# A change to a kernel

A Trainium2 kernel in raw Bass. Each change is traced through the code before it is run; then its result is given, and at the end why.

## The inputs

The reference program's inputs, by name, type and shape:

~~~text
L0_attn_x: float32 [4, 512, 256]
L0_attn_wq: float32 [256, 256]
L0_attn_wk: float32 [64, 256]
L0_attn_wv: float32 [64, 256]
L0_attn_wo: float32 [256, 256]
L0_ffn_SU_ug: float32 [256]
L0_ffn_SU_dp: float32 [1024]
L0_ffn_Wscale_ug: float32 [2048]
L0_ffn_Wscale_dp: float32 [256]
L0_ffn_W_up: float32 [1024, 256]
L0_ffn_W_gate: float32 [1024, 256]
L0_ffn_W_down: float32 [256, 1024]
L1_attn_weight_qkv: float32 [768, 256]
L1_attn_weight_out: float32 [256, 256]
L1_ffn_gate_weight: float32 [64, 256]
L1_ffn_e_score_correction_bias: float32 [64]
L1_ffn_gate_proj: float32 [64, 176, 256]
L1_ffn_up_proj: float32 [64, 176, 256]
L1_ffn_down_proj: float32 [64, 256, 176]
~~~

## The kernel

This version passes the check below. Parts that the changes do not touch are left out, as marked.

~~~python
import numpy as np
from contextlib import ExitStack
import concourse.bass as bass
from concourse import mybir
F32 = mybir.dt.float32
BF16 = mybir.dt.bfloat16
FP16 = mybir.dt.float16
U32 = mybir.dt.uint32
I32 = mybir.dt.int32
ALU = mybir.AluOpType
ACT = mybir.ActivationFunctionType
AX = mybir.AxisListType
P = 128
B, T, D = 4, 512, 256
TOK = B * T
NT = TOK // P
TPB = T // P
KD = D // P
EPS = 1e-5
H0, HKV, HD = 32, 8, 8
REP = H0 // HKV
QK = H0 * HD + HKV * HD
QKV = QK + HKV * HD
SCALE0 = HD ** -0.5
NP_ = 3
NC_ = NP_ * NP_
SROWS = 96
MROW = NC_ * HD
VW = 32
# ... lines 30 to 33 left out
NE, TOPK, NG, TOPG = 64, 8, 8, 4
EPG = NE // NG
INTER1 = 176
HI1 = INTER1 // 2
RSCALE = 2.5
NBLK = (TOK * TOPK + NE * P) // P
BPN = 48
assert NBLK == TPB * BPN
NLOAD = NBLK + 4
ROW = D + NE
SCRATCH = {
# ... lines 45 to 50 left out
def sbuf(ctx, nc, name, shape, dt=F32):
    return ctx.enter_context(nc.sbuf_tensor(name, shape, dt))
def psum(ctx, nc, name, shape, dt=F32):
    return ctx.enter_context(nc.psum_tensor(name, shape, dt))
def sems(ctx, nc, *names):
    return [ctx.enter_context(nc.semaphore(n)) for n in names]
def prime(eng, *semaphores):
    for s in semaphores:
        eng.sem_inc(s, 1)
def apart(eng, sem):
    eng.sem_inc(sem, 1)
class Chain:
    def __init__(self, eng, sem):
        self.eng, self.sem, self.base, self.n = eng, sem, 0, 0
    def did(self, ins):
        ins.then_inc(self.sem, 1)
        self.n += 1
    def last(self):
        self.eng.wait_ge(self.sem, self.base + self.n)
    def step(self, ins):
        self.did(ins)
        self.last()
    def enter(self, i, per):
        self.start = self.n
        self.base = i * per
    def leave(self, count, per):
        assert self.n - self.start == per, (self.n - self.start, per)
        self.base, self.n = 0, self.start + count * per
def layer0(nc, t, x_sb, yn):
    ctx = ExitStack()
    with ctx:
        HEADS = B * H0 // REP * REP
        STEPS = HEADS // HKV
        LAG, END = 12, HEADS + 12 + 5
        EARLY, OWN = TPB + 1, TPB
        FFN0 = 1
        HALF = T // 2
        NQ, NV, NX = 3, 3, 3
        STEPS_R, NS_ = 7, NP_ * 2 + 2
        RQ = MROW + NP_
        ident = sbuf(ctx, nc, "a_ident", [P, P])
        identb = sbuf(ctx, nc, "a_identb", [P, P], BF16)
        causal = sbuf(ctx, nc, "a_causal", [P, P], BF16)
        mask = sbuf(ctx, nc, "a_mask", [P, T])
        w_qkv = sbuf(ctx, nc, "a_w_qkv", [P, KD, QKV])
        rope = sbuf(ctx, nc, "a_rope", [P, TPB, 2, HD])
        w_gu = sbuf(ctx, nc, "a_w_gu", [P, KD, 2, INTER0])
        w_down = sbuf(ctx, nc, "a_w_down", [P, NI0, D])
        scales = sbuf(ctx, nc, "a_scales", [P, KD + 3 * NI0])
        warm = sbuf(ctx, nc, "a_warm", [P, 1])
        half_g = sbuf(ctx, nc, "a_half_g", [P, NI0])
        half_gu = sbuf(ctx, nc, "a_half_gu", [P, NI0])
        stats = sbuf(ctx, nc, "a_stats", [P, NT, 6])
        mv = sbuf(ctx, nc, "a_mv", [P, NT, 2])
        var = sbuf(ctx, nc, "a_var", [P, NT])
        std = sbuf(ctx, nc, "a_std", [P, NT])
        rstd = sbuf(ctx, nc, "a_rstd", [P, NT])
        xnT = sbuf(ctx, nc, "a_xnT", [P, NX, KD, HALF])
# ... lines 109 to 117 left out
        qT = sbuf(ctx, nc, "a_qT", [RQ, NQ, HKV, T], BF16)
        kT = sbuf(ctx, nc, "a_kT", [RQ, 2, HKV, T], BF16)
# ... lines 120 to 124 left out
        probs = sbuf(ctx, nc, "a_probs", [P, HKV, 1280])
# ... lines 126 to 132 left out
        ws_dp = spare[:, 8576:8832]
        su_ug, su_dp = scales[:, 0:KD], scales[:, KD:KD + NI0]
        ws_ug = scales[:, KD + NI0:KD + 3 * NI0].rearrange("p (m i) -> p m i", m=2)
        ps_s = psum(ctx, nc, "a_ps_s", [P, 2, 512])
        ps_e = psum(ctx, nc, "a_ps_e", [P, 2, 512])
        ps_y = psum(ctx, nc, "a_ps_y", [P, 512])
        ps_t = psum(ctx, nc, "a_ps_t", [P, TPB, P])
        ps_f = psum(ctx, nc, "a_ps_f", [P, 512])
        ps_r = psum(ctx, nc, "a_ps_r", [P, 512])
        ps_parts = ps_r[:, :].bitcast(BF16).rearrange("p (m c) -> p m c", c=P)
        ps_h = (ps_f[:, :], ps_t[:, :, :].rearrange("p a c -> p (a c)"))
        (id_in, const_in, mask_in, ones_in, had_in, wgu_in, wd_in, wqkv_in, scale_in, dve_step, pool_step,
         had_ready, had_copied, down_had, down_copied, w_ready, v_clear, var_ready, std_ready, rstd_ready,
         xn_dve, xn_pool, xT_ready, xT_copied, qkv_ready, qkv_copied, parts_dve, parts_pool,
         partsT_ready, staged, gu_ready, th_ready, g_ready, h_ready, down_ready, added,
         max_ready, max_done, mT_ready, neg_ready, m_rested, m_split, m_in, st_ready, exp_done, pv_done,
         y_copied, yT_ready, den_ready, norm_done, rot_dve, rot_pool, half_ready, warm_set, pad_set) = sems(
            ctx, nc, *("a_" + s for s in (
                "id_in const_in mask_in ones_in had_in wgu_in wd_in wqkv_in scale_in dve_step pool_step "
                "had_ready had_copied down_had down_copied w_ready v_clear var_ready std_ready rstd_ready "
                "xn_dve xn_pool xT_ready xT_copied qkv_ready qkv_copied parts_dve parts_pool "
                "partsT_ready staged gu_ready th_ready g_ready h_ready down_ready added "
                "max_ready max_done mT_ready neg_ready m_rested m_split m_in st_ready exp_done pv_done "
                "y_copied yT_ready den_ready norm_done rot_dve rot_pool half_ready warm_set pad_set").split()))
        x_in = sems(ctx, nc, *(f"a_x_in{b}" for b in range(B)))
        q_loaded = sems(ctx, nc, *(f"a_q_loaded{i}" for i in range(NQ)))
        stored = sems(ctx, nc, "a_stored0", "a_stored1")
        k_loaded = sems(ctx, nc, "a_k_loaded0", "a_k_loaded1")
        block = ctx.enter_context(nc.Block())
        UNITS = [[(0, 0)], [(3, 0), (1, P)], [(2, 0)]]
        UCOL = [0, 512, 1024, 1280]
        MUNITS = [[(3, 0)], [(2, 0), (0, 3 * P)], [(1, 0)]]
        def ffn_at(s):
            n, c = divmod(s - FFN0, 16)
            return (n, c) if 0 <= n < 2 * B and c < 12 else (None, None)
        def front_at(s, c):
            f = s // 8 + EARLY
            return f if s >= 0 and s % 8 == c and f < NT else None
        def parts_at(s):
            f = (s - 2) // 8 + EARLY - 1
            return f if s % 8 == 2 and f < NT else None
        def group_at(s, c):
            n = s - LAG - 4 - c
            return n // 4 if n >= 0 and n % 4 == 0 and n < HEADS else None
        def part_rows(b, h0, h1):
            return t["qk_parts"][b].rearrange("m p s -> (m p) s")[h0 * NP_ * HD:h1 * NP_ * HD]
        def load_k(eng, b):
            if b >= 2:
                eng.wait_ge(st_ready, (b - 1) * 32 * 3)
            for j in range(NP_):
                for i in range(NP_):
                    r = (j * NP_ + i) * HD
                    eng.dma_start(kT[r:r + HD, b % 2],
                                  part_rows(b, H0, H0 + HKV).rearrange("(h j d) s -> j d h s", j=NP_, d=HD)[j])\
                       .then_inc(k_loaded[b % 2], 16)
        @block.sync
        def _(sp):
            def load_x(b):
                sp.dma_start(x_sb[:, TPB * b:TPB * (b + 1), :],
                             t["x"][T * b:T * (b + 1), :].rearrange("(i p) d -> p i d", p=P))\
                  .then_inc(x_in[b], 16)
# ... lines 194 to 202 left out
            for r in range(2):
                sp.dma_start(kT[MROW:RQ, r], t["ones"].to_broadcast([NP_, HKV, T])).then_inc(ones_in, 16)
            def store(f):
                sp.wait_ge(staged, f + 1)
                sp.dma_start(t["qk_parts"][f // TPB, :, :, f % TPB * P:(f % TPB + 1) * P]
                             .rearrange("m p s -> p m s"), stage[:, f % 2]).then_inc(stored[f % 2], 16)
            def load_q(n):
                b, h = divmod(n, REP)
                if n >= NQ:
                    sp.wait_ge(st_ready, (n - NQ + 1) * HKV * 3)
                for j in range(NP_):
                    r = j * NP_ * HD
                    sp.dma_start(qT[r:r + NP_ * HD, n % NQ],
                                 part_rows(b, 0, H0).rearrange("(g h x) s -> h x g s", h=REP, x=NP_ * HD)[h])\
                      .then_inc(q_loaded[n % NQ], 16)
            def load_maximum(n):
                sp.wait_ge(m_split, (n + 1) * NP_)
                for p in range(NP_):
                    sp.dma_start(qT[MROW + p:MROW + p + 1, n % NQ].rearrange("p g s -> p (g s)"),
                                 m_parts[:, n % 2, p, :]).then_inc(m_in, 16)
            for f in range(TPB):
                store(f)
# ... lines 225 to 240 left out
        def rotated(f):
            return (rot_dve, f * STEPS_R + 3) if f < OWN else (rot_pool, (f - OWN) * STEPS_R + 3)
# ... lines 243 to 267 left out
        def normalize_x(E, f, done):
            E.tensor_scalar(yn[:, f, :], x_sb[:, f, :], mv[:, f, 0:1], rstd[:, f:f + 1],
                            ALU.subtract, ALU.mult).then_inc(done, 1)
        @block.gpsimd
        def _(pool):
# ... lines 273 to 276 left out
            def split(n):
                pool.wait_ge(neg_ready, n + 1)
                if n >= 2:
                    pool.wait_ge(m_in, (n - 1) * NP_ * 16)
                mp = m_parts[:, n % 2]
                nc.gpsimd.tensor_copy(mp[:, 0, :], negmaxT[:, :]).then_inc(m_split, 1)
                pool.wait_ge(m_split, n * NP_ + 1)
                nc.gpsimd.tensor_tensor(m_rest[:, :], negmaxT[:, :], mp[:, 0, :], ALU.subtract)\
                  .then_inc(m_rested, 1)
                pool.wait_ge(m_rested, n + 1)
                nc.gpsimd.tensor_copy(mp[:, 1, :], m_rest[:, :]).then_inc(m_split, 1)
                pool.wait_ge(m_split, n * NP_ + 2)
                nc.gpsimd.tensor_tensor(mp[:, 2, :], m_rest[:, :], mp[:, 1, :], ALU.subtract)\
                  .then_inc(m_split, 1)
            pool.wait_ge(rstd_ready, 2)
            normalize_x(nc.gpsimd, TPB, xn_pool)
# ... lines 293 to 296 left out
            for n in range(STEPS + 1):
                f = n + EARLY
                if n:
                    split(n - 1)
                if f + 1 < NT:
                    normalize_x(nc.gpsimd, f + 1, xn_pool)
                if f < NT:
                    rotate(pool, nc.gpsimd, f, rot_pool, parts_pool)
        @block.scalar
        def _(act):
            act.dma_start(x_sb[:, 0:TPB, :], t["x"][0:T, :].rearrange("(i p) d -> p i d", p=P)).then_inc(x_in[0], 16)
            act.dma_start(ident[:, :], t["ident"]).then_inc(id_in, 16)
            act.dma_start(w_qkv[:, :, :], t["w_qkv0T"].rearrange("(k p) i -> p k i", p=P)).then_inc(wqkv_in, 16)
            act.dma_start(rope[:, :, :, :], t["rope"]).then_inc(const_in, 16)
            act.dma_start(identb[:, :], t["identb"]).then_inc(const_in, 16)
            act.dma_start(causal[:, :], t["causal"]).then_inc(const_in, 16)
            act.dma_start(scales[:, :], t["scales"]).then_inc(scale_in, 16)
            act.dma_start(ws_dp, t["ws_dp"]).then_inc(scale_in, 16)
            act.wait_ge(warm_set, 1)
            nc.scalar.activation(warm[:, :], warm[:, :], ACT.Sqrt).then_inc(warm_set, 1)
            def copy_xT(f):
                act.wait_ge(xT_ready, f + 1)
                n = f // 2
                if n >= NX:
                    act.wait_ge(gu_ready, (n - NX + 1) * NI0)
                ps = ps_s[:, f % 2, 0:D] if f < EARLY else ps_r[:, 0:D]
                nc.scalar.activation(xnT[:, n % NX, :, f % 2 * P:(f % 2 + 1) * P],
                                     ps.rearrange("p (k c) -> p k c", k=KD), ACT.Copy).then_inc(xT_copied, 1)
            def copy_qkv(f):
                act.wait_ge(qkv_ready, f + 1)
                if f >= 2:
                    act.wait_ge(*rotated(f - 2))
                if f // TPB >= NV:
                    act.wait_ge(pv_done, (f // TPB - NV + 1) * 8)
                ps = ps_e[:, f % 2, :] if f < EARLY else ps_r[:, :]
                nc.scalar.activation(qk[:, f % 2, :], ps[:, 0:QK], ACT.Copy).then_inc(qkv_copied, 1)
                nc.scalar.activation(v_pad[:, f % (NV * TPB), :, 0:HD],
                                     ps[:, QK:QKV].rearrange("p (g d) -> p g d", d=HD),
                                     ACT.Copy).then_inc(qkv_copied, 1)
            def copy_parts(f):
                act.wait_ge(partsT_ready, f + 1)
                if f >= 2:
                    act.wait_ge(stored[f % 2], f // 2 * 16)
                nc.scalar.activation(stage[:, f % 2], ps_parts, ACT.Copy).then_inc(staged, 1)
            def root(b0, b1, n):
                act.wait_ge(var_ready, n)
                nc.scalar.activation(std[:, b0 * TPB:b1 * TPB], var[:, b0 * TPB:b1 * TPB], ACT.Sqrt)\
                   .then_inc(std_ready, 1)
            def copy_down(c):
                act.wait_ge(down_had, c + 1)
                nc.scalar.activation(wd_a[:, 2 * c:2 * c + 2, :],
                                     ps_h[c % 2].rearrange("p (j d) -> p j d", d=D),
                                     ACT.Copy).then_inc(down_copied, 1)
# ... lines 350 to 374 left out
            def tanh(n, i):
                act.wait_ge(gu_ready, n * NI0 + i + 1)
                if n * NI0 + i >= 2:
                    act.wait_ge(h_ready, n * NI0 + i - 1)
                nc.scalar.activation(th[:, i % 2, :], ps_f[:, 0:HALF], ACT.Tanh,
                                     scale=half_g[:, i:i + 1]).then_inc(th_ready, 1)
            act.wait_ge(half_ready, 1)
            for s in range(END):
# ... lines 383 to 386 left out
                if y is not None:
                    act.wait_ge(pv_done, y + 1)
                    if y:
                        act.wait_ge(yT_ready, y)
                    nc.scalar.activation(y_raw[:, :], ps_y[:, :], ACT.Copy).then_inc(y_copied, 1)
                i = s - LAG
                if 0 <= i < HEADS:
                    if i >= 8:
                        act.wait_ge(pv_done, i // 4 - 1)
                    elif i == 0:
                        act.wait_ge(w_ready, 2)
                    for u in range(3):
                        act.wait_ge(st_ready, i * 3 + u + 1)
                        w = UCOL[u + 1] - UCOL[u]
                        nc.scalar.activation(probs[:, i % HKV, UCOL[u]:UCOL[u + 1]],
                                             ps_e[:, (i * 3 + u) % 2, 0:w],
                                             ACT.Exp, scale=SCALE0).then_inc(exp_done, 1)
                f = front_at(s, 1)
                if f is not None:
# ... lines 406 to 413 left out
        def _(dve):
            V = nc.vector
            ch = Chain(dve, dve_step)
            def statistics(b0, b1):
                for f in range(b0 * TPB, b1 * TPB):
                    if f % TPB == 0:
                        dve.wait_ge(x_in[f // TPB], 16)
                    ch.did(V.bn_stats(stats[:, f, :], x_sb[:, f, :]))
                ch.last()
                for f in range(b0 * TPB, b1 * TPB):
                    ch.did(V.bn_aggr(mv[:, f, :], stats[:, f, :]))
                ch.last()
                s = slice(b0 * TPB, b1 * TPB)
                V.tensor_scalar(var[:, s], mv[:, s, 1], EPS, None, ALU.add).then_inc(var_ready, 1)
            def invert(b0, b1, n):
                s = slice(b0 * TPB, b1 * TPB)
                dve.wait_ge(std_ready, n)
                V.reciprocal(rstd[:, s], std[:, s]).then_inc(rstd_ready, 1)
                dve.wait_ge(rstd_ready, n)
# ... lines 433 to 437 left out
            statistics(1, 2)
            dve.wait_ge(const_in, 48)
            rotate(dve, V, 0, rot_dve, parts_dve)
            invert(1, 2, 2)
# ... lines 442 to 451 left out
            def down_piece(n):
                if n == 0:
                    dve.wait_ge(down_copied, 4)
                if n < 6:
                    h, src, dst = 1 << n // 2, (wd_a, wd_raw, wd_a)[n // 2], (wd_raw, wd_a, wd_raw)[n // 2]
                    a = src.rearrange("p (u r h) d -> p u r (h d)", r=2, h=h)
                    o = dst.rearrange("p (u r h) d -> p u r (h d)", r=2, h=h)
                    ch.step(V.tensor_tensor(o[:, :, n % 2, :], a[:, :, 0, :], a[:, :, 1, :],
                                            ALU.subtract if n % 2 else ALU.add))
                elif n < 8:
                    s = slice((n - 6) * 4, (n - 5) * 4)
                    ch.step(V.tensor_tensor(wd_raw[:, s, :], wd_raw[:, s, :],
                                            su_dp[:, s].rearrange("p (j a) -> p j a", a=1)
                                            .to_broadcast([P, 4, D]), ALU.mult))
                else:
                    s = slice((n - 8) * 4, (n - 7) * 4)
                    V.tensor_tensor(w_down[:, s, :], wd_raw[:, s, :],
                                    ws_dp.rearrange("p (a d) -> p a d", a=1).to_broadcast([P, 4, D]),
                                    ALU.mult).then_inc(w_ready, 1)
            def max_unit(i, u):
                n = i * 3 + u
                dve.wait_ge(max_ready, n + 1)
                if n >= 2:
                    dve.wait_ge(max_done, n - 1)
                for q, c in MUNITS[u]:
                    w = (q + 1) * P
                    ins = V.tensor_tensor_reduce(masked[:, n % 2, c:c + w], ps_s[:, n % 2, c:c + w],
                                                 mask[:, T - w:T], 1.0, -3e38, ALU.add, ALU.max,
                                                 headmax[:, i // HKV % 2, i % HKV, q:q + 1])
                ins.then_inc(max_done, 1)
            def normalize(y):
                dve.wait_ge(yT_ready, y + 1)
                y4 = ps_t[:, :, :].rearrange("p a (j c) -> p a j c", c=VW)
                V.reciprocal(rden[:, :, :], y4[:, :, :, HD]).then_inc(den_ready, 1)
                dve.wait_ge(den_ready, y + 1)
                n, G = divmod(y, 2)
                b, h = divmod(n, REP)
                o = yn[:, b * TPB:(b + 1) * TPB, :].rearrange("p a (G j r d) -> p a G j r d", G=2, j=4, r=REP)
                V.tensor_tensor(o[:, :, G, :, h, :], y4[:, :, :, 0:HD],
                                rden[:, :, :].rearrange("p a (j c) -> p a j c", c=1)
                                .to_broadcast([P, TPB, 4, HD]), ALU.mult).then_inc(norm_done, 1)
            def gate(n, i):
                dve.wait_ge(th_ready, n * NI0 + i + 1)
                V.scalar_tensor_tensor(th[:, i % 2, :], th[:, i % 2, :], 1.0, ps_f[:, 0:HALF],
                                       ALU.add, ALU.mult).then_inc(g_ready, 1)
                if n and i == 0:
                    dve.wait_ge(down_ready, n * 2)
                dve.wait_ge(g_ready, n * NI0 + i + 1)
                V.scalar_tensor_tensor(hT[:, i, :], ps_f[:, HALF:2 * HALF], half_gu[:, i:i + 1],
                                       th[:, i % 2, :], ALU.mult, ALU.mult).then_inc(h_ready, 1)
            def add(n, i):
                f = n * 2 + i
                dve.wait_ge(down_ready, f + 1)
                V.tensor_tensor(x_sb[:, f, :], x_sb[:, f, :], ps_f[:, 0:D], ALU.add).then_inc(added, 1)
            for s in range(END):
# ... lines 507 to 509 left out
                if s % HKV == 1 and s > HKV and s // HKV <= STEPS:
                    n = s // HKV - 1
                    dve.wait_ge(mT_ready, n + 1)
                    if n:
                        dve.wait_ge(m_split, n * NP_)
                    V.tensor_scalar(negmaxT[:, :], ps_t[0:HKV * TPB, 0, :], -1.0, None, ALU.mult)\
                     .then_inc(neg_ready, 1)
                if s < HEADS:
                    max_unit(s, 0)
                n, c = ffn_at(s - 1)
                if n is not None:
                    if c < NI0:
                        gate(n, c)
                    elif c % 2:
                        add(n, (c - NI0) // 2)
                if s < HEADS:
                    max_unit(s, 1)
                    max_unit(s, 2)
                for n in range(*((0, 2), (2, 4))[s] if s < 2 else (s + 2, min(s + 3, 10))):
                    down_piece(n)
        @block.tensor
        def _(pe):
            def transpose_x(f):
                if f < OWN:
                    pe.wait_ge(xn_dve, f + 1)
                else:
                    pe.wait_ge(xn_pool, f - OWN + 1)
                if f < EARLY:
                    if f >= 2:
                        pe.wait_ge(xT_copied, f - 1)
                else:
                    if f >= 6:
                        pe.wait_ge(qkv_copied, f * 2)
                    pe.wait_ge(staged, min(f - 1, TPB))
                ps = ps_s[:, f % 2, :] if f < EARLY else ps_r[:, :]
                for k in range(KD):
# ... lines 546 to 548 left out
            def project(f):
                pe.wait_ge(xT_copied, f + 1)
                if f < EARLY:
                    if f >= 2:
                        pe.wait_ge(qkv_copied, (f - 1) * 2)
                else:
                    pe.wait_ge(staged, f)
                ps = ps_e[:, f % 2, :] if f < EARLY else ps_r[:, :]
                for k in range(KD):
                    ins = nc.tensor.matmul(ps[:, 0:QKV], xnT[:, f // 2 % NX, k, f % 2 * P:(f % 2 + 1) * P],
                                           w_qkv[:, k, :], start=(k == 0), stop=(k == KD - 1))
                ins.then_inc(qkv_ready, 1)
            def parts_T(f):
                if f < OWN:
                    pe.wait_ge(parts_dve, f + 1)
                else:
                    pe.wait_ge(parts_pool, f - OWN + 1)
                if f >= TPB:
                    pe.wait_ge(xT_copied, min(f + 2, NT))
                if f:
                    pe.wait_ge(staged, f)
                for m in range(NS_):
                    ins = nc.tensor.transpose(ps_parts[:, m, :], parts[:, f % 2, m * P:(m + 1) * P], identb[:, :])
                ins.then_inc(partsT_ready, 1)
# ... lines 573 to 587 left out
            pe.wait_ge(wgu_in, 32)
            pe.wait_ge(const_in, 48)
            for c in range(8):
                m, w, h = c // 4, c // 2 % 2, c % 2
# ... lines 592 to 605 left out
            def max_scores(i, u):
                n, g = divmod(i, HKV)
                b = n // REP
                if g == 0 and u == 0:
                    pe.wait_ge(q_loaded[n % NQ], (n // NQ + 1) * NP_ * 16)
                    if n % REP == 0:
                        pe.wait_ge(k_loaded[b % 2], (b // 2 + 1) * 9 * 16)
                x = i * 3 + u
                if x >= 2:
                    pe.wait_ge(max_done, x - 1)
                else:
                    pe.wait_ge(xT_copied, EARLY)
                for a, c in MUNITS[u]:
                    ins = nc.tensor.matmul(ps_s[:, x % 2, c:c + (a + 1) * P],
                                           qT[0:MROW, n % NQ, g, a * P:(a + 1) * P],
                                           kT[0:MROW, b % 2, g, 0:(a + 1) * P], start=True, stop=True,
                                           skip_group_check=True)
                ins.then_inc(max_ready, 1)
            def key_scores(i, u):
                n, g = divmod(i, HKV)
                b = n // REP
                if g == 0 and u == 0:
                    pe.wait_ge(m_in, (n + 1) * NP_ * 16)
                x = i * 3 + u
                if x >= 2:
                    pe.wait_ge(exp_done, x - 1)
                else:
                    pe.wait_ge(qkv_copied, EARLY * 2)
                for a, c in UNITS[u]:
                    nc.tensor.matmul(ps_e[:, x % 2, c:c + T - a * P], kT[:, b % 2, g, a * P:(a + 1) * P],
                                     qT[:, n % NQ, g, a * P:T], start=True, stop=False,
                                     skip_group_check=True)
                    ins = nc.tensor.matmul(ps_e[:, x % 2, c:c + P], identb[:, :], causal[:, :],
                                           start=False, stop=True, skip_group_check=True)
                ins.then_inc(st_ready, 1)
            def values(y, u):
                n, G = divmod(y, 2)
                b = n // REP
                if u == 0:
                    if y:
                        pe.wait_ge(y_copied, y)
                pe.wait_ge(exp_done, (4 * y + 3) * 3 + u + 1)
                for a, c in UNITS[u]:
                    for j in range(4):
                        ins = nc.tensor.matmul(
                            ps_y[VW * j:VW * (j + 1), a * P:T],
                            v_pad[:, b % NV * TPB + a, 4 * G + j, :],
                            probs[:, 4 * G + j, UCOL[u] + c:UCOL[u] + c + T - a * P],
                            start=(a == 0), stop=(u == 2), skip_group_check=True)
                if u == 2:
                    ins.then_inc(pv_done, 1)
            def transpose_y(y):
                pe.wait_ge(y_copied, y + 1)
                if y:
                    pe.wait_ge(norm_done, y)
                n = (LAG + 4 * y + 7) // HKV - 1
                pe.wait_ge(neg_ready, min(n + 1, STEPS))
                for a in range(TPB):
                    ins = nc.tensor.transpose(ps_t[:, a, :], y_raw[:, a * P:(a + 1) * P], ident[:, :])
                ins.then_inc(yT_ready, 1)
            def transpose_max(n):
                pe.wait_ge(max_done, (n + 1) * HKV * 3)
                if n == 0:
                    pe.wait_ge(had_copied, 8)
                y = (HKV * (n + 1) - LAG - 7 + 3) // 4
                if y > 0:
                    pe.wait_ge(norm_done, min(y, 2 * STEPS))
                if n:
                    pe.wait_ge(neg_ready, n)
                nc.tensor.transpose(ps_t[0:HKV * TPB, 0, :],
                                    headmax[:, n % 2].rearrange("p g a -> p (g a)"),
                                    ident[:, :]).then_inc(mT_ready, 1)
            def gate_up(n, i):
                if n * NI0 + i:
# ... lines 680 to 740 left out
def layer1_front(nc, t, x_sb, yn, xT, logits):
    ctx = ExitStack()
    with ctx:
# ... lines 744 to 764 left out
        def _(sp):
            sp.dma_start(ident[:, :], t["ident"]).then_inc(w_in, 16)
            for w, name in ((w_o, "woT"), (w_r, "routerT")):
                sp.dma_start(w[:, :, :], t[name].rearrange("(k p) i -> p k i", p=P)).then_inc(w_in, 16)
            for n in range(NT):
                sp.wait_ge(xn_ready, n + 1)
                sp.dma_start(t["rows"][n * P:(n + 1) * P, 0:D], xn[:, n, :]).then_inc(xn_stored, 16)
            sp.wait_ge(xn_stored, NT * 16)
        @block.gpsimd
        def _(pool):
            for n in range(NT):
                pool.wait_ge(rstd_ready, n // TPB + 1)
                nc.gpsimd.tensor_scalar(xn[:, n, :], x_sb[:, n, :], mv[:, n, 0:1], rstd[:, n:n + 1],
                                        ALU.subtract, ALU.mult).then_inc(xn_ready, 1)
        @block.scalar
        def _(act):
            def copy_yT(n):
                act.wait_ge(yT_ready, n + 1)
                if n >= 2:
                    act.wait_ge(o_ready, n - 1)
                nc.scalar.activation(yT[:, n % 2, :], ps_yT[:, n % 2, 0:D], ACT.Copy).then_inc(yT_copied, 1)
            def root(b):
                act.wait_ge(var_ready, b + 1)
                nc.scalar.activation(std[:, b * TPB:(b + 1) * TPB], var[:, b * TPB:(b + 1) * TPB],
                                     ACT.Sqrt).then_inc(std_ready, 1)
            def copy_xT(n):
                act.wait_ge(xT_ready, n + 1)
                nc.scalar.activation(xT[:, n, :], ps_xT[:, n % 2, 0:D], ACT.Copy).then_inc(xT_copied, 1)
            def copy_r(n):
                act.wait_ge(r_ready, n + 1)
                nc.scalar.activation(logits[:, n, :], ps_r[:, n % 2, 0:NE], ACT.Copy).then_inc(r_copied, 1)
# ... lines 796 to 809 left out
        def _(dve):
            ch = Chain(dve, step)
            V = nc.vector
# ... lines 813 to 834 left out
            def transpose_y(n):
                if n >= 2:
                    pe.wait_ge(yT_copied, n - 1)
                for k in range(KD):
                    ins = nc.tensor.transpose(ps_yT[:, n % 2, k * P:(k + 1) * P],
                                              yn[:, n, k * P:(k + 1) * P], ident[:, :])
                ins.then_inc(yT_ready, 1)
            def output(n):
                pe.wait_ge(yT_copied, n + 1)
                if n >= 2:
                    pe.wait_ge(x_added, n - 1)
                for k in range(KD):
                    ins = nc.tensor.matmul(ps_o[:, n % 2, 0:D], yT[:, n % 2, k * P:(k + 1) * P], w_o[:, k, :],
                                           start=(k == 0), stop=(k == KD - 1))
                ins.then_inc(o_ready, 1)
            def transpose_x(n):
                pe.wait_ge(xn_ready, n + 1)
                if n >= 2:
                    pe.wait_ge(xT_copied, n - 1)
                for k in range(KD):
                    ins = nc.tensor.transpose(ps_xT[:, n % 2, k * P:(k + 1) * P],
                                              xn[:, n, k * P:(k + 1) * P], ident[:, :])
                ins.then_inc(xT_ready, 1)
            def router(n):
                pe.wait_ge(xT_copied, n + 1)
                if n >= 2:
                    pe.wait_ge(r_copied, n - 1)
                for k in range(KD):
                    ins = nc.tensor.matmul(ps_r[:, n % 2, 0:NE], xT[:, n, k * P:(k + 1) * P], w_r[:, k, :],
                                           start=(k == 0), stop=(k == KD - 1))
                ins.then_inc(r_ready, 1)
# ... lines 866 to 878 left out
def layer1_routing(nc, t, logits, xT, qkv1, block_expert, expert_f, inv, dst, last):
    ctx = ExitStack()
    with ctx:
        NOH, POOL = 10, 5
# ... lines 883 to 932 left out
        def slot_code(j):
            i, k = j // 8, j % 8
            return 2.0 ** (2 * k + i // (NT // 2) - 7)
        def one_hots(eng, E, j, ready):
            if j >= NOH:
                eng.wait_ge(oh_used, j - NOH + 1)
            E.tensor_scalar(oh_p[:, j % NOH, :], iota[:, 0:P], pos[:, 0, j:j + 1],
                            tok_id[:, j // 8:j // 8 + 1], ALU.is_equal, ALU.mult).then_inc(ready, 1)
            E.tensor_scalar(oh_b[:, j % NOH, :], iota[:, :], pos[:, 1, j:j + 1], slot_code(j),
                            ALU.is_equal, ALU.mult).then_inc(ready, 1)
        @block.sync
        def _(sp):
# ... lines 945 to 951 left out
            sp.dma_start(blk_id[:, :], t["blk_id"]).then_inc(const_in, 16)
            sp.dma_start(pad_id[:, :], t["pad_id"]).then_inc(const_in, 16)
            sp.wait_ge(zeroed, 1)
            sp.dma_start(t["rows"][TOK:TOK + P, :], zeros[:, :]).then_inc(cleared, 16)
# ... lines 956 to 959 left out
            sp.dma_start(t["blocks"].rearrange("(c p) -> p c", p=P), be_i[:, :],
                         allow_slow_non_contiguous=True).then_inc(be_out, 16)
            sp.dma_start(t["blocks_f"].rearrange("(c p) -> p c", p=P), be[:, :],
                         allow_slow_non_contiguous=True).then_inc(be_out, 16)
            sp.wait_ge(be_out, 32)
            sp.dma_start(block_expert[:, :], t["blocks"].rearrange("(a c) -> a c", a=1))\
# ... lines 966 to 971 left out
        def _(pool):
            pool.memset(zeros[:, :], 0.0).then_inc(zeroed, 1)
            pool.wait_ge(const_in, 6 * 16)
            pool.wait_ge(pos_ready, 1)
            for j in range(POOL - 1, NT * 8, POOL):
                one_hots(pool, nc.gpsimd, j, oh_ready_pool)
        @block.scalar
        def _(act):
            nc.scalar.activation(sc[:, :, :], logits[:, :, :], ACT.Sigmoid).then_inc(sig_done, 1)
            for n in range(NT):
                act.wait_ge(qkv_ready, n + 1)
                nc.scalar.activation(qkv1[:, n, :].rearrange("p (a c) -> p a c", a=2),
                                     ps_qkv[:, n % 2, :, 0:384], ACT.Copy).then_inc(qkv_copied, 1)
        @block.vector
        def _(dve):
            ch = Chain(dve, step)
            V = nc.vector
            def tt(out, a, b, op):
                ch.step(V.tensor_tensor(out, a, b, op))
# ... lines 991 to 1005 left out
            tt(gs[:, :, :].rearrange("p n g -> p (n g)"), hi[:, :, 0], lo[:, :, 1], ALU.add)
            dve.wait_ge(const_in, 6 * 16)
            gg = [P, NT * NG, NG]
            mine = gs[:, :, :].rearrange("p n (g a) -> p (n g) a", a=1).to_broadcast(gg)
# ... lines 1010 to 1098 left out
        def _(pe):
            def qkv(n, c):
                if n >= 2 and c == 0:
                    pe.wait_ge(qkv_copied, n - 1)
                for k in range(KD):
                    ins = nc.tensor.matmul(ps_qkv[:, n % 2, c, 0:384], xT[:, n, k * P:(k + 1) * P],
                                           w_qkv[:, k, c * 384:(c + 1) * 384],
                                           start=(k == 0), stop=(k == KD - 1))
                if c:
                    ins.then_inc(qkv_ready, 1)
            pe.wait_ge(wqkv_in, 16)
            for n in range(10):
                qkv(n, 0)
                qkv(n, 1)
            pe.wait_ge(const_in, 6 * 16)
            pe.wait_ge(sel_ready, 1)
            half = NT // 2
# ... lines 1116 to 1132 left out
                qkv(n, 0)
                qkv(n, 1)
            rest = {24: (14, 0), 48: (14, 1), 72: (15, 0), 96: (15, 1)}
            for j in range(NT * 8):
                if j % POOL == POOL - 1:
                    pe.wait_ge(oh_ready_pool, 2 * (j // POOL + 1))
                else:
                    pe.wait_ge(oh_ready, 2 * (j - j // POOL + 1))
                if j in rest:
                    qkv(*rest[j])
                nc.tensor.matmul(ps_inv[:, 0:NLOAD], oh_p[:, j % NOH, :], oh_b[:, j % NOH, :],
                                 start=(j == 0), stop=(j == NT * 8 - 1)).then_inc(oh_used, 1)
def layer1_experts(nc, t, x_sb, qkv1, block_expert, expert_f, inv, dst, last):
    ctx = ExitStack()
    with ctx:
        NS, NW, NY, NQ = 8, 8, 4, 4
        LEAD, NF = 2, 6
        PAIRS = B * (B + 1) // 2
        ident = sbuf(ctx, nc, "e_ident", [P, P])
        iota = sbuf(ctx, nc, "e_iota", [P, NE])
        w_o = sbuf(ctx, nc, "e_w_o", [P, KD, D])
        w_gu = sbuf(ctx, nc, "e_w_gu", [P, NW, KD, 2 * INTER1])
        w_d = sbuf(ctx, nc, "e_w_d", [HI1, NW, 2, D])
        x = sbuf(ctx, nc, "e_x", [P, NS, ROW])
        xT = sbuf(ctx, nc, "e_xT", [P, 2, KD * P])
        pick = sbuf(ctx, nc, "e_pick", [P, NE])
        weight = sbuf(ctx, nc, "e_weight", [P, NQ])
        sg = sbuf(ctx, nc, "e_sg", [P, 2, INTER1])
        h = sbuf(ctx, nc, "e_h", [P, 2, INTER1])
        hT = sbuf(ctx, nc, "e_hT", [HI1, 2, 2 * P])
        y = sbuf(ctx, nc, "e_y", [P, NY, D])
# ... lines 1164 to 1190 left out
        def done_of(i):
            return (x_done_b, i // 3 + 1) if i % 3 == 2 else (x_done_a, i - (i + 1) // 3 + 1)
        def add_up(eng, E, i, did, done):
            f, n = i % NF, 4 * (done_of(i)[1] - 1)
            eng.wait_ge(y8_in[f], (i // NF + 1) * 16)
            for half in (4, 2, 1):
                n += 1
                E.tensor_tensor(y8[:, f, 0:half * D], y8[:, f, 0:half * D],
                                y8[:, f, half * D:2 * half * D], ALU.add).then_inc(did, 1)
                eng.wait_ge(did, n)
            n += 1
            E.tensor_tensor(x_sb[:, i, :], x_sb[:, i, :], y8[:, f, 0:D], ALU.add).then_inc(did, 1)
            eng.wait_ge(did, n)
            eng.sem_inc(done, 1)
        def part(j):
            n, x = divmod(j, BPN)
            if x < 4 * B:
                return n, x // 4, x % 4
            x -= 4 * B + 1
            if x < 0:
                return n, B - 1, 5
            return (n, x // 7, 6 + x % 7) if x < 7 * B else (n, 0, None)
        @block.sync
        def _(sp):
            sp.dma_start(ident[:, :], t["ident"]).then_inc(const_in, 16)
            sp.dma_start(iota[:, :], t["iota_f"].partition_broadcast(P)).then_inc(const_in, 16)
            sp.dma_start(w_o[:, :, :], t["wo1T"].rearrange("(k p) i -> p k i", p=P))\
              .then_inc(const_in, 16)
            def landed(e):
                sp.wait_ge(w_in[e % NW], (e // NW + 1) * 32)
                sp.sem_inc(w_ready, 1)
            for e in range(NE):
# ... lines 1223 to 1233 left out
            for b in range(NY):
                sp.wait_ge(y_out[b], NBLK // NY * 16)
            for i in range(NT):
                f = i % NF
# ... lines 1238 to 1243 left out
        def _(pool):
            def gather(j):
                pool.indirect_dma_start(x[:, j % NS, :], None, t["rows"],
                                        bass.IndirectOffsetOnAxis(inv[:, j:j + 1], 0))\
                    .then_inc(x_in[j % NS], 16)
            def refill(j):
                pool.wait_ge(xT_ready, j - NS + 1)
                pool.wait_ge(weighed, j - NS + 1)
                apart(pool, waits)
                gather(j)
# ... lines 1254 to 1257 left out
            for j in range(NBLK):
                pool.wait_ge(y_copied, j + 1)
                pool.indirect_dma_start(t["y8"], bass.IndirectOffsetOnAxis(dst[:, j:j + 1], 0),
                                        y[:, j % NY, :], None).then_inc(y_out[j % NY], 16)
                if j + NS + LEAD < NBLK:
                    refill(j + NS + LEAD)
        @block.scalar
        def _(act):
            def silu(j):
                act.wait_ge(gu_ready, j + 1)
                if j >= 2:
                    act.wait_ge(h_ready, j - 1)
                nc.scalar.activation(sg[:, j % 2, :], ps_gu[:, j % 2, 0:INTER1], ACT.Silu)\
                  .then_inc(silu_ready, 1)
            def copy_y(j):
                act.wait_ge(y_ready, j + 1)
                act.wait_ge(weighed, j + 1)
                if j >= NY:
                    act.wait_ge(y_out[j % NY], j // NY * 16)
                nc.scalar.activation(y[:, j % NY, :], ps_y[:, 0:D], ACT.Copy,
                                     scale=weight[:, j % NQ:j % NQ + 1]).then_inc(y_copied, 1)
            for j in range(NBLK + 2):
                n, l, k = part(j) if j < NBLK else (0, 0, None)
# ... lines 1281 to 1297 left out
        def _(dve):
            V = nc.vector
            ch = Chain(dve, step)
            def copy_x(j):
                dve.wait_ge(xT_ready, j + 1)
                V.tensor_copy(xT[:, j % 2, :], ps_xT[:, 0:D]).then_inc(xT_copied, 1)
            def weigh(j):
                if j >= NQ:
                    dve.wait_ge(y_copied, j - NQ + 1)
                if j:
                    dve.wait_ge(weighed, j)
                V.scalar_tensor_tensor(pick[:, :], iota[:, :], expert_f[:, j:j + 1],
                                       x[:, j % NS, D:ROW], ALU.is_equal, ALU.mult,
                                       accum_out=weight[:, j % NQ:j % NQ + 1]).then_inc(weighed, 1)
            def gate(j):
                dve.wait_ge(silu_ready, j + 1)
                if j >= 2:
                    dve.wait_ge(hT_ready, j - 1)
                V.tensor_tensor(h[:, j % 2, :], sg[:, j % 2, :], ps_gu[:, j % 2, INTER1:2 * INTER1],
                                ALU.mult).then_inc(h_ready, 1)
            def copy_h(j):
                dve.wait_ge(hT_ready, j + 1)
                if j >= 2:
                    dve.wait_ge(y_ready, j - 1)
                V.tensor_copy(hT[:, j % 2, :], ps_hT[0:HI1, 0:2 * P]).then_inc(hT_copied, 1)
# ... lines 1323 to 1326 left out
                def cols(a, b, c):
                    x4 = qkv1[:, :, c * D:(c + 1) * D].rearrange("p (l n) d -> p l n d", n=TPB)
                    return x4[:, a:b, n, :]
# ... lines 1330 to 1384 left out
        def _(pe):
            pe.wait_ge(const_in, 48)
            def transpose_x(j):
                pe.wait_ge(x_in[j % NS], (j // NS + 1) * 16)
                if j:
                    pe.wait_ge(xT_copied, j)
                for k in range(KD):
                    ins = nc.tensor.transpose(ps_xT[:, k * P:(k + 1) * P],
                                              x[:, j % NS, k * P:(k + 1) * P], ident[:, :])
                ins.then_inc(xT_ready, 1)
            def expert_of(j):
                return pe.value_load(block_expert[0:1, j:j + 1], min_val=0, max_val=NE - 1)
            def gate_up(j, expert):
                pe.wait_ge(xT_copied, j + 1)
                pe.wait_ge(w_ready, expert + 1)
                for k in range(KD):
                    ins = nc.tensor.matmul(
                        ps_gu[:, j % 2, 0:2 * INTER1], xT[:, j % 2, k * P:(k + 1) * P],
                        w_gu[:, bass.ds(expert & (NW - 1), 1), k, :].rearrange("p a i -> p (a i)"),
                        start=(k == 0), stop=(k == KD - 1))
                ins.then_inc(gu_ready, 1)
            def transpose_h(j):
                pe.wait_ge(h_ready, j + 1)
                if j:
                    pe.wait_ge(hT_copied, j)
                for k in range(2):
                    ins = nc.tensor.transpose(ps_hT[0:HI1, k * P:(k + 1) * P],
                                              h[:, j % 2, k * HI1:(k + 1) * HI1], ident[:, :])
                ins.then_inc(hT_ready, 1)
            def down(j, expert):
                pe.wait_ge(hT_copied, j + 1)
                if j:
                    pe.wait_ge(y_copied, j)
                for k in range(2):
                    ins = nc.tensor.matmul(
                        ps_y[:, 0:D], hT[:, j % 2, k * P:(k + 1) * P],
                        w_d[:, bass.ds(expert & (NW - 1), 1), k, :].rearrange("p a d -> p (a d)"),
                        start=(k == 0), stop=(k == 1))
                ins.then_inc(y_ready, 1)
# ... lines 1424 to 1460 left out
def kernel_program(nc, t):
    ctx = ExitStack()
    with ctx:
# ... lines 1464 to 1471 left out
        last = sbuf(ctx, nc, "last", [1, NE], I32)
        with nc.sbuf_tensor("logits", [P, NT, NE], F32) as logits, \
                nc.sbuf_tensor("xT", [P, NT, KD * P], F32) as xT:
            layer1_front(nc, t, x_sb, yn, xT, logits)
            layer1_routing(nc, t, logits, xT, qkv1, block_expert, expert_f, inv, dst, last)
        layer1_experts(nc, t, x_sb, qkv1, block_expert, expert_f, inv, dst, last)
def constants():
    c = {}
    h = np.array([[1.0]])
    while h.shape[0] < P:
        h = np.block([[h, h], [h, -h]])
    c["had"] = np.stack([h / 16, -h / 16, h / 32], axis=1).astype(np.float32)
    c["ident"] = np.eye(P, dtype=np.float32)
    causal = np.where(np.arange(P)[None, :] > np.arange(P)[:, None], -3e38, 0.0)
    c["mask"] = np.concatenate([np.zeros((P, T - P)), causal], axis=1).astype(np.float32)
    c["causal"] = causal.T.astype(np.dtype("bfloat16"))
    before = np.arange(P)[:, None] < np.arange(P)[None, :]
    c["sums"] = np.stack([before, np.ones((P, P))], axis=1).astype(np.dtype("bfloat16"))
    g = np.arange(NG)
    c["order"] = np.stack([g[None, :] < g[:, None], g[None, :] > g[:, None]])\
        .astype(np.float32).reshape(-1)
    c["tok_id"] = (1 + (np.arange(P)[:, None] + P * (np.arange(NT)[None, :] % (NT // 2))) / 1024.0)\
        .astype(np.float32)
    c["pad_id"] = (np.arange(P)[:, None] + np.array([TOK, TOK * TOPK + 60])).astype(np.float32)
    c["iota_f"] = np.arange(NE).astype(np.float32)
    c["blk_id"] = (np.arange(P)[:, None] + P * np.arange(2)[None, :]).astype(np.float32)
    c["iota"] = np.arange(NLOAD).astype(np.float16)
    c["ones"] = np.ones((1, HKV, T)).astype(np.dtype("bfloat16"))
    c["identb"] = np.eye(P).astype(np.dtype("bfloat16"))
    theta = (1.0 / 10000.0 ** (np.arange(0, HD, 2, dtype=np.float32) / HD)).astype(np.float32)
    freqs = np.arange(T, dtype=np.float32)[:, None] * theta[None, :]
# ... lines 1503 to 1507 left out
def kernel(**inputs):
# ... lines 1509 to 1530 left out
    for name, v in given.items():
        arrays[name] = _np.ascontiguousarray(v)
        t[name] = nc.dram_tensor(name, arrays[name].shape, _mybir.dt.from_np(arrays[name].dtype),
                                 kind="ExternalInput").ap()
    for name, (shape, dt) in SCRATCH.items():
        t[name] = nc.dram_tensor(name, shape, dt).ap()
    t["out"] = nc.dram_tensor("out", (TOK, D), F32, kind="ExternalOutput").ap()
# ... lines 1538 to 1541 left out
~~~

## The check

Each version is built for the chip and then run in the instruction-level simulator with its race detector on. The run must end, and the outputs must be finite and agree with the reference within bounds. A version can fail by a data race, a semaphore race, a deadlock, NaN or inf, wrong values, a read of memory that it has not written, or a refusal by the build. The simulator fills memory that was never written with NaN and refuses most reads of bytes that still belong to an earlier tile. The race detector takes semaphore waits and drains, with what follows from them, as order. Queue order serves between TensorE's matmuls and transposes, except in the row-tile case below; on another engine it does not order a compute instruction's write after an earlier compute instruction's read, whatever the distance. It also counts as data races, when nothing orders them, two engines on one PSUM bank and 32-partition quadrant, reads included; two matmuls from different row tiles of one tiling mode into one bank and quadrant; and two Pool instructions in which different Q7 cores both read or both write the same 16 partitions, the cores being counted from each operand's start partition. A wait on an engine's compute instruction covers its earlier compute instructions. Most reads of SBUF or PSUM bytes last written under another tensor's name are refused, padding included.

## Change 1, to the kernel above

~~~diff
--- before.py
+++ after.py
@@ -90,7 +90,7 @@
         RQ = MROW + NP_
         ident = sbuf(ctx, nc, "a_ident", [P, P])
         identb = sbuf(ctx, nc, "a_identb", [P, P], BF16)
-        causal = sbuf(ctx, nc, "a_causal", [P, P], BF16)
+        keep = sbuf(ctx, nc, "a_keep", [P, P])
         mask = sbuf(ctx, nc, "a_mask", [P, T])
         w_qkv = sbuf(ctx, nc, "a_w_qkv", [P, KD, QKV])
         rope = sbuf(ctx, nc, "a_rope", [P, TPB, 2, HD])
@@ -145,14 +145,14 @@
          had_ready, had_copied, down_had, down_copied, w_ready, v_clear, var_ready, std_ready, rstd_ready,
          xn_dve, xn_pool, xT_ready, xT_copied, qkv_ready, qkv_copied, parts_dve, parts_pool,
          partsT_ready, staged, gu_ready, th_ready, g_ready, h_ready, down_ready, added,
-         max_ready, max_done, mT_ready, neg_ready, m_rested, m_split, m_in, st_ready, exp_done, pv_done,
+         max_ready, max_done, mT_ready, neg_ready, m_rested, m_split, m_in, st_ready, exp_done, diag_kept, pv_done,
          y_copied, yT_ready, den_ready, norm_done, rot_dve, rot_pool, half_ready, warm_set, pad_set) = sems(
             ctx, nc, *("a_" + s for s in (
                 "id_in const_in mask_in ones_in had_in wgu_in wd_in wqkv_in scale_in dve_step pool_step "
                 "had_ready had_copied down_had down_copied w_ready v_clear var_ready std_ready rstd_ready "
                 "xn_dve xn_pool xT_ready xT_copied qkv_ready qkv_copied parts_dve parts_pool "
                 "partsT_ready staged gu_ready th_ready g_ready h_ready down_ready added "
-                "max_ready max_done mT_ready neg_ready m_rested m_split m_in st_ready exp_done pv_done "
+                "max_ready max_done mT_ready neg_ready m_rested m_split m_in st_ready exp_done diag_kept pv_done "
                 "y_copied yT_ready den_ready norm_done rot_dve rot_pool half_ready warm_set pad_set").split()))
         x_in = sems(ctx, nc, *(f"a_x_in{b}" for b in range(B)))
         q_loaded = sems(ctx, nc, *(f"a_q_loaded{i}" for i in range(NQ)))
@@ -309,7 +309,7 @@
             act.dma_start(w_qkv[:, :, :], t["w_qkv0T"].rearrange("(k p) i -> p k i", p=P)).then_inc(wqkv_in, 16)
             act.dma_start(rope[:, :, :, :], t["rope"]).then_inc(const_in, 16)
             act.dma_start(identb[:, :], t["identb"]).then_inc(const_in, 16)
-            act.dma_start(causal[:, :], t["causal"]).then_inc(const_in, 16)
+            act.dma_start(keep[:, :], t["keep"]).then_inc(const_in, 16)
             act.dma_start(scales[:, :], t["scales"]).then_inc(scale_in, 16)
             act.dma_start(ws_dp, t["ws_dp"]).then_inc(scale_in, 16)
             act.wait_ge(warm_set, 1)
@@ -479,6 +479,12 @@
                                                  mask[:, T - w:T], 1.0, -3e38, ALU.add, ALU.max,
                                                  headmax[:, i // HKV % 2, i % HKV, q:q + 1])
                 ins.then_inc(max_done, 1)
+            def keep_diagonal(i):
+                dve.wait_ge(exp_done, (i + 1) * 3)
+                p, k = probs[:, i % HKV, :], keep[:, :].rearrange("p (a c) -> p a c", a=1).to_broadcast([P, 2, P])
+                for d in (p[:, 512:768].rearrange("p (a c) -> p a c", a=2),
+                          p.rearrange("p (a c) -> p a c", c=256)[:, 0:5:4, 0:P]):
+                    V.tensor_tensor(d, d, k, ALU.min).then_inc(diag_kept, 1)
             def normalize(y):
                 dve.wait_ge(yT_ready, y + 1)
                 y4 = ps_t[:, :, :].rearrange("p a (j c) -> p a j c", c=VW)
@@ -525,6 +531,8 @@
                 if s < HEADS:
                     max_unit(s, 1)
                     max_unit(s, 2)
+                if 0 <= s - LAG < HEADS:
+                    keep_diagonal(s - LAG)
                 for n in range(*((0, 2), (2, 4))[s] if s < 2 else (s + 2, min(s + 3, 10))):
                     down_piece(n)
         @block.tensor
@@ -632,11 +640,9 @@
                 else:
                     pe.wait_ge(qkv_copied, EARLY * 2)
                 for a, c in UNITS[u]:
-                    nc.tensor.matmul(ps_e[:, x % 2, c:c + T - a * P], kT[:, b % 2, g, a * P:(a + 1) * P],
-                                     qT[:, n % NQ, g, a * P:T], start=True, stop=False,
-                                     skip_group_check=True)
-                    ins = nc.tensor.matmul(ps_e[:, x % 2, c:c + P], identb[:, :], causal[:, :],
-                                           start=False, stop=True, skip_group_check=True)
+                    ins = nc.tensor.matmul(ps_e[:, x % 2, c:c + T - a * P], kT[:, b % 2, g, a * P:(a + 1) * P],
+                                           qT[:, n % NQ, g, a * P:T], start=True, stop=True,
+                                           skip_group_check=True)
                 ins.then_inc(st_ready, 1)
             def values(y, u):
                 n, G = divmod(y, 2)
@@ -644,7 +650,8 @@
                 if u == 0:
                     if y:
                         pe.wait_ge(y_copied, y)
-                pe.wait_ge(exp_done, (4 * y + 3) * 3 + u + 1)
+                if u == 0:
+                    pe.wait_ge(diag_kept, (4 * y + 4) * 2)
                 for a, c in UNITS[u]:
                     for j in range(4):
                         ins = nc.tensor.matmul(
@@ -1484,7 +1491,7 @@
     c["ident"] = np.eye(P, dtype=np.float32)
     causal = np.where(np.arange(P)[None, :] > np.arange(P)[:, None], -3e38, 0.0)
     c["mask"] = np.concatenate([np.zeros((P, T - P)), causal], axis=1).astype(np.float32)
-    c["causal"] = causal.T.astype(np.dtype("bfloat16"))
+    c["keep"] = np.where(causal.T < 0, 0.0, 3e38).astype(np.float32)
     before = np.arange(P)[:, None] < np.arange(P)[None, :]
     c["sums"] = np.stack([before, np.ones((P, P))], axis=1).astype(np.dtype("bfloat16"))
     g = np.arange(NG)
~~~

### Trace

1. The hunks, in order:
   - `causal` (BF16, 256 B per partition) becomes `keep` (F32, 512 B).
   - Semaphore `diag_kept` is added in both the tuple and the string.
   - The third `const_in` DMA now loads `keep`.
   - `keep_diagonal(i)` is new on DVE. It waits on `exp_done`, rewrites two pairs of blocks of `probs[:, i % HKV]`, and increments `diag_kept` twice.
   - The DVE loop calls it at the end of step s for i = s - LAG.
   - `key_scores` drops the accumulating mask matmul into `ps_e`.
   - `values` waits on `diag_kept` at u == 0 instead of on `exp_done` for each unit.
   - The host constant `causal` becomes `keep`.

2. `keep` and its load. The three transfers on `const_in` are still `rope`, `identb` and `keep`, 48 in all. DVE executes `dve.wait_ge(const_in, 48)` before `rotate(dve, V, 0, ...)`, well before the loop, so its bytes have landed under that name. The host array is float32 [128, 128], matching the tile. DRAM tensors come from `for name, v in given.items()`; how `given` is filled is left out. SBUF grows by 256 B and the total cannot be formed from the printed lines.

3. Semaphore names. Tuple and string both have `exp_done diag_kept pv_done`, so the positional unpacking stays aligned. The 55 original shared names become 56, plus 4 + 3 + 2 + 2 others, 67 against 256 per core.

4. Which columns are diagonal? `UCOL = [0, 512, 1024, 1280]`.
   - Unit 0 has (0, 0): key block 0 at 0:512, diagonal 0:128.
   - Unit 1 has (3, 0) at 512:640, all diagonal, and (1, P) at 640:1024, diagonal 640:768.
   - Unit 2 has (2, 0) at 1024:1280, diagonal 1024:1152.

   The first view, `p[:, 512:768]` with a=2, covers 512:640 and 640:768. The second splits 1280 into five groups of 256 and takes `0:5:4`, groups 0 and 4, columns 0:128 and 1024:1152. All four blocks are hit once and nothing else is.

5. Orientation. The scores put keys on partitions and queries on columns. The old product `identb.T @ causal` added `causal.T`, which is negative where key > query. `keep` is 0 exactly there and 3e38 elsewhere. `min` therefore zeroes future keys and leaves the others, whose exponentials are at most about 1 because `max_unit` uses the causal maximum.

6. Can an unmasked future score spoil something before the `min`? Its exponent can exceed zero, since the maximum excludes it. A finite value gives min(v, 0) = 0, and even +inf gives min(inf, 0) = 0. A NaN would need a NaN score, and both operands are the finite ones used before. No read lies between the exp and the `min` except the `min` itself. Whether the inputs ever drive the exponent past overflow cannot be told from the page; if a bare inf in `probs` counted as "on the way", that would be the exposure. The clamp by `min`, unlike a multiply by 0, makes no NaN.

7. Operand rules for the two DVE instructions. Both inputs and the output are F32 in SBUF starting at partition 0, shape [128, 2, 128]; `keep` repeats by a zero-step dimension, as a source may. The Trainium skill's VectorE page describes hangs for two SBUF inputs starting in different quadrants; here both start in quadrant 0. Input and output are the same elements in the same order, and `tensor_tensor` has no 2-port mode, so the split-half overlap hazard does not arise. The two instructions touch disjoint columns, and neither touches PSUM.

8. DVE against ACT on `probs`. For i = 0 the wait is `exp_done` >= 3, for i = 60 it is 183, for i = 127 it is 384. ACT alone increments it three times per i, so all three units have landed. Slot reuse: ACT's exp for i = 8 waits `pv_done` >= 1, and `values(0, ...)` waited for `diag_kept` >= 8, covering i = 0..3. For i = 12 it waits for 2, covering i = 4..7. For i = 127 it waits for 30, group 29, i = 116..119, which includes slot reuse from i = 119. The DVE write is thus ordered before the new ACT write through PE.

9. PE reads. `values(y)` reads slots 4G..4G+3, i = 4y..4y+3. The wait (4y + 4) * 2 is 8 for y = 0, 128 for y = 15, 256 for y = 31; DVE produces 2 * 128 = 256. ACT's non-diagonal columns are ordered too: exp increment, DVE wait, DVE increment, PE wait. The units u = 1, 2 have no wait of their own, but they follow u = 0 and that wait already covers the entire group. The removed `exp_done` waits protected no PSUM reuse: `key_scores` keeps its own `exp_done` wait and `ps_y` keeps `y_copied`.

10. PSUM flags. Previously the score matmul had `stop=False` and the mask added with `start=False`. Now unit 1 runs two matmuls in one bank, each `start=True`, on columns 0:128 and 128:512. The second clears the bank's bits, not its data, per the Trainium skill's PSUM page; nothing accumulates afterwards, so the values remain. `st_ready` is incremented on the last matmul, still once per unit, so `load_q` and `load_k` counts hold.

11. Does DVE waiting on ACT close a cycle? At step s, DVE waits for exp of i = s - 12, which needs `key_scores` of that i, which needs earlier exps and, at g == 0, `m_in`. For i = 8n that is step 8n + 12, while `neg_ready` n + 1 comes from DVE at step 8n + 9, an earlier step. ACT's exp for i >= 8 needs `pv_done` i // 4 - 1: for i = 8, group 0, needing `keep_diagonal(3)` of step 15, against step 20. For i = 127 it needs group 29, `keep_diagonal(119)` of step 131, against 139.

12. The reverse edge: could `values(y, 0)` stand in PE's queue before `key_scores(4y + 3)`? The old wait on `exp_done` (4y + 3) * 3 + 1 already needed unit 0 of that i; the new wait needs units 1 and 2 as well. `group_at(s, c)` yields y at s = 16 + 4y + c, one step or more after s = 15 + 4y where the exp and `keep_diagonal(4y + 3)` run, for c >= 0. The PE loop itself is left out. In DVE step s, `max_unit` and `gate` precede `keep_diagonal`, so PE work of step s that feeds on them is not held by it.

13. Range and tail. DVE's s runs to 144, so i = 127 at s = 139 is reached. `down_piece` ends by s = 7, before the first call at s = 12.

14. Weighing. No fault follows from the printed lines. The riskiest access is PE's read of `probs` for all units under one wait, closed by `pe.wait_ge(diag_kept, (4 * y + 4) * 2)` following `dve.wait_ge(exp_done, (i + 1) * 3)`. The residual risks are the unseen PE loop order and an overflowing exp of a future key. The forecast is a pass.

Verdict before the run: it passes the check (chance of passing: 83 in 100).

### Result

The version produced NaN or inf.

~~~text
NonfiniteError: dt.float32@a_ps_e_set:[[1024, 128], [1, 512]]_acted has 7 nonfinite elements, 0.01068115234375%
~~~

## Trying a fix

Step 6 named this exposure. The message's 7 nonfinite elements are 0.0107% of 128 x 512 outputs of a 512-column Exp on `a_ps_e`. The repair must bound the exponent before `Exp`; ACT can cap it at zero without a new wait on another engine.

~~~diff
--- before.py
+++ after.py
@@ -146,5 +146,5 @@
          xn_dve, xn_pool, xT_ready, xT_copied, qkv_ready, qkv_copied, parts_dve, parts_pool,
          partsT_ready, staged, gu_ready, th_ready, g_ready, h_ready, down_ready, added,
-         max_ready, max_done, mT_ready, neg_ready, m_rested, m_split, m_in, st_ready, exp_done, diag_kept, pv_done,
+         max_ready, max_done, mT_ready, neg_ready, m_rested, m_split, m_in, st_ready, capped, exp_done, diag_kept, pv_done,
          y_copied, yT_ready, den_ready, norm_done, rot_dve, rot_pool, half_ready, warm_set, pad_set) = sems(
             ctx, nc, *("a_" + s for s in (
@@ -153,5 +153,5 @@
                 "xn_dve xn_pool xT_ready xT_copied qkv_ready qkv_copied parts_dve parts_pool "
                 "partsT_ready staged gu_ready th_ready g_ready h_ready down_ready added "
-                "max_ready max_done mT_ready neg_ready m_rested m_split m_in st_ready exp_done diag_kept pv_done "
+                "max_ready max_done mT_ready neg_ready m_rested m_split m_in st_ready capped exp_done diag_kept pv_done "
                 "y_copied yT_ready den_ready norm_done rot_dve rot_pool half_ready warm_set pad_set").split()))
         x_in = sems(ctx, nc, *(f"a_x_in{b}" for b in range(B)))
@@ -399,7 +399,9 @@
                         act.wait_ge(st_ready, i * 3 + u + 1)
                         w = UCOL[u + 1] - UCOL[u]
-                        nc.scalar.activation(probs[:, i % HKV, UCOL[u]:UCOL[u + 1]],
-                                             ps_e[:, (i * 3 + u) % 2, 0:w],
-                                             ACT.Exp, scale=SCALE0).then_inc(exp_done, 1)
+                        pr = probs[:, i % HKV, UCOL[u]:UCOL[u + 1]]
+                        nc.scalar.activation(pr, ps_e[:, (i * 3 + u) % 2, 0:w],
+                                             ACT.Relu, scale=-SCALE0).then_inc(capped, 1)
+                        act.wait_ge(capped, i * 3 + u + 1)
+                        nc.scalar.activation(pr, pr, ACT.Exp, scale=-1.0).then_inc(exp_done, 1)
                 f = front_at(s, 1)
                 if f is not None:
~~~

`Relu` at `-SCALE0` followed by `Exp` at -1.0 yields exp(min(x, 0)), at most about 1. Causal exponents exceed zero only by rounding, so their values stay. `capped` orders the in-place read, and `exp_done` still covers the PSUM read. SBUF does not grow and one semaphore is added. Remaining risks are an unsupported `Relu` and a later race or cycle through the left-out PE loop that the overflow hid. Chance of passing: 85 in 100.

The patched version passed the check.

The run confirms that capping the exponent at zero before `ACT.Exp` removes the nonfinite values, and that `capped` brings no race or deadlock in the simulator; the patched version was not run on a chip. The patch cures the fault. It leaves the mask matmul out and keeps `keep_diagonal`, and gives up the single ScalarE pass: all of `UCOL`'s 1280 columns per i, not just the diagonal blocks, take a `Relu` as well.

## Why change 1 failed

The deciding rule is the check's: every output that it inspects must be finite, also an intermediate that a later `min` would overwrite. Before the change, the `identb` times `causal` matmul put about -3e38 on future keys ahead of the exp, so their exponentials were 0.

`max_unit` adds `mask` before `ALU.max`, so the subtracted maximum bounds only the allowed keys. fp32 exp overflows near 88.7, and with `SCALE0` = 0.354 a raw excess of about 251 is enough.

By IEEE `min`, inf against 0 gives 0 and only future positions are affected, so a chip might produce right outputs. Harm on a chip is unclear; the failing version was not run on one.

The trace in hindsight. Step 6 went wrong. It reached the place, said "Its exponent can exceed zero", and closed on "even +inf gives min(inf, 0) = 0". That judged the final value, while the check requires finite values along the way. Step 6 itself left open whether "a bare inf in `probs` counted as "on the way"", and step 14 ranked that as residual risk. Step 14 put PE's read of `probs` above it as the riskiest access, which was the wrong order.

The excess that overflows, about 251 in raw score, was never computed. The input magnitudes are not printed, so from the page overflow was possible but not provable; a single element is enough. The patched version caps the exponent itself, so it does not depend on those magnitudes.

Step 5 bounded only the allowed keys, which is correct and does not help the others. The semaphore counts in steps 3, 8, 9, 11 and 12 hold.

To carry over. When a mask moves from before an exp to after it, check that the subtracted maximum also covers the masked entries. If it does not, exp can overflow to a nonfinite intermediate that the check refuses, even though a later `min` would erase it.
